# A change to a kernel

A Trainium2 kernel in raw Bass. Each change is traced through the code before it is run; then its result is given, and at the end why.

## The inputs

From the reference program:

~~~python
kernel_name = 'mk_decoder_postln_d1_seqx_r4_1eff5d'
~~~

The reference program's inputs, by name, type and shape:

~~~text
x: float32 [64, 256, 256]
ctx_1024: float32 [64, 120, 256]
L0_attn_W_in: float32 [1064, 256]
L0_attn_conv_w: float32 [544, 1, 4]
L0_attn_conv_b: float32 [544]
L0_attn_dt_bias: float32 [8]
L0_attn_A_log: float32 [8]
L0_attn_D: float32 [8]
L0_attn_norm_w: float32 [512]
L0_attn_W_out: float32 [256, 512]
L0_xattn_ln_m_w: float32 [256]
L0_xattn_ln_m_b: float32 [256]
L0_xattn_ln_l_w: float32 [256]
L0_xattn_ln_l_b: float32 [256]
L0_xattn_Wq: float32 [256, 512]
L0_xattn_Wkv: float32 [256, 1024]
L0_xattn_Wout: float32 [512, 256]
L0_ffn_cn_w1: float32 [256, 256]
L0_ffn_cn_b1: float32 [256]
L0_ffn_cn_w2: float32 [256, 128]
L0_ffn_cn_b2: float32 [128]
L0_ffn_cn_w3: float32 [128, 64]
L0_ffn_cn_b3: float32 [64]
L0_ffn_cn_w4: float32 [64, 1]
L0_ffn_cn_b4: float32 [1]
L0_ffn_gc_w1: float32 [256, 128]
L0_ffn_gc_b1: float32 [128]
L0_ffn_gc_w2: float32 [128, 64]
L0_ffn_gc_b2: float32 [64]
L0_ffn_gc_w3: float32 [64, 1]
L0_ffn_gc_b3: float32 [1]
L0_ffn_adaptive_range: float32 [1]
~~~

## The kernel

This version passes the check below. Parts that the changes do not touch are left out, as marked.

~~~python
from functools import partial
class Token:
    def __init__(self, sem, value):
        self.sem, self.value = sem, value
class Lane:
    def __init__(self, program, stage, engine, sem):
        self.program, self.stage, self.engine, self.sem, self.count = program, stage, engine, sem, 0
    def __call__(self, build, *args, after=(), signal=True, by=1, sem=None, ns=None, table=None, **kw):
        if sem is None and signal:
            self.count += by
            done = Token(self.sem, self.count)
        else:
            done = sem
        self.program.append((self.stage, self.engine, [t for t in after if t], partial(build, *args, **kw),
                             done, by, ns or duration(self.engine, args, kw), table))
        return done
class Stage:
    def __init__(self, program, name, sems):
        self.pe, self.act, self.dve, self.pool, self.sp = (
            Lane(program, name, e, s) for e, s in zip(("pe", "act", "dve", "pool", "sp"), sems))
def duration(engine, args, kw):
    shapes = [tuple(a.shape) for a in list(args) + list(kw.values()) if hasattr(a, "shape")]
# ... lines 23 to 42 left out
    def __init__(self, ap):
        self.ap, self.freed = ap, []
class Ring:
    def __init__(self, banks):
        self.banks, self.n = banks, 0
    def next(self):
        self.n += 1
        return self.banks[(self.n - 1) % len(self.banks)]
def order(program):
    HOP, SWITCH = 100, 1300
# ... lines 53 to 64 left out
    def when(t):
        for value, time in reached.get(id(t.sem), ()):
            if value >= t.value:
                return time
        return None
# ... lines 70 to 94 left out
        stage, engine, after, build, done, by, ns, table = program[i]
# ... lines 96 to 121 left out
ROW_B, ROW_DT, ROW_C, TAIL = 0, 32, 64, 80
def decoder_layer(nc, x, xT, ctx_in, par_in, w_in, w_out, wq, wkv, wo, cw1, cw2, cw3, cw4, gw1, gw2, gw3, out):
# ... lines 124 to 126 left out
    ALU, ACT, AX = mybir.AluOpType, mybir.ActivationFunctionType, mybir.AxisListType
    NSEQ, L, D = x.shape
    J = ctx_in.shape[1]
    P = 128
    KT = D // P
    TT = L // P
    H, HD, NS = 8, 64, 16
    DI = H * HD
    CT = DI // P
    NK = J + L
    JT = [(0, J)] + [(J + P * t, P) for t in range(TT)]
    TRI = L + P
    EPS = 1e-5
# ... lines 140 to 142 left out
    with es:
        def sb(name, shape, dt=F32):
            return es.enter_context(nc.sbuf_tensor(name, shape, dt))
        def sem(name):
            return es.enter_context(nc.semaphore(name))
        par = sb("par", [P, NPAR])
        def prm(name, i=0, rows=slice(0, P)):
            a = cols[name][0] + i
            return par[rows, a:a + 1]
        WIN = 2 * DI + TAIL
        w_in_hi, w_in_lo = sb("w_in_hi", [P, KT, WIN], F32R), sb("w_in_lo", [P, KT, WIN], F32R)
        wq_hi, wq_lo = sb("wq_hi", [P, KT, DI], F32R), sb("wq_lo", [P, KT, DI], F32R)
        wkv_hi, wkv_lo = sb("wkv_hi", [P, KT, 2 * DI], F32R), sb("wkv_lo", [P, KT, 2 * DI], F32R)
        w_out_sb, wo_sb = sb("w_out_sb", [P, CT, D]), sb("wo_sb", [P, CT, D])
        cw1_sb, cw2_sb = sb("cw1_sb", [P, KT, D]), sb("cw2_sb", [P, KT, P])
        cw3_sb, cw4_sb = sb("cw3_sb", [P, HD]), sb("cw4_sb", [P, 1])
        cw4_row = sb("cw4_row", [P, P])
        gw1_sb, gw2_sb = sb("gw1_sb", [P, KT, P]), sb("gw2_sb", [P, HD])
        gw3_sb, gw3_row = sb("gw3_sb", [P, 1]), sb("gw3_row", [P, P])
        ident, ones = sb("ident", [P, P]), sb("ones", [P, L])
# ... lines 163 to 165 left out
        minus_half = sb("minus_half", [P, TT])
        half_b4, half_g3 = sb("half_b4", [P, 1]), sb("half_g3", [P, 1])
        sign = sb("sign", [P, 1])
        tf_gain, gf_gain, c_base = sb("tf_gain", [P, 1]), sb("gf_gain", [P, 1]), sb("c_base", [P, 1])
        xT_sb, x_sb = sb("xT_sb", [P, 2, KT, L]), sb("x_sb", [P, 2, TT, D])
        ctx_sb = sb("ctx_sb", [P, 2, D])
        out_sb = sb("out_sb", [P, 2, TT, D])
        x_hi, x_lo = sb("x_hi", [P, KT, L], F32R), sb("x_lo", [P, KT, L], F32R)
        u, th = sb("u", [P, CT + 1, L]), sb("th", [P, CT + 1, L])
        xc, gate = sb("xc", [P, CT, L]), sb("gate", [P, CT, L])
        Bz, Cz = sb("Bz", [P, L]), sb("Cz", [P, L])
        dt_a, dt_e = sb("dt_a", [P, L]), sb("dt_e", [P, L])
# ... lines 178 to 181 left out
        G = sb("G", [P, TRI])
        Lm = sb("Lm", [P, H, TRI])
        xdt = sb("xdt", [P, TT, DI])
        g = sb("g", [P, CT, L])
        yD, sq = u[:, 0:CT, :], th[:, 0:CT, :]
        ms, rms = sb("ms", [P, TT]), sb("rms", [P, TT])
        x1_pre, x1 = sb("x1_pre", [P, TT, D]), sb("x1", [P, 2, TT, D])
        ctx_n, x1_n = sb("ctx_n", [P, D]), sb("x1_n", [P, TT, D])
        kv, kv_hi, kv_lo = sb("kv", [P, KT, NK]), sb("kv_hi", [P, KT, NK], F32R), sb("kv_lo", [P, KT, NK], F32R)
        qT = sb("qT", [P, CT, L])
        kz = sb("kz", [P, H, NK])
        V = sb("V", [P, len(JT), DI])
        NP = 4
        prob, psum_row, prow_inv = sb("prob", [P, NP, NK]), sb("psum_row", [P, NP]), sb("prow_inv", [P, NP])
        nmax = sb("nmax", [P, NP])
        probT = sb("probT", [P, NP, len(JT), L])
        oT = sb("oT", [P, CT, L])
        x2 = sb("x2", [P, TT, D])
        x2T = sb("x2T", [P, 2, KT, L])
        x2sum = sb("x2sum", [P, 2, KT])
        f_cur = sb("f_cur", [P, 2, KT, L])
        h1, h2, h3 = sb("h1", [P, KT, L]), sb("h2", [P, L]), sb("h3", [P, L])
        t4, cpl, tw = sb("t4", [P, L]), sb("cpl", [P, L]), sb("tw", [P, KT, L])
        g1, g2, tg = sb("g1", [P, 1]), sb("g2", [P, 1]), sb("tg", [P, 1])
        f_sum = tw
# ... lines 207 to 210 left out
                    sb(f"rs_{n}", [P, TT])) for n in ("mix", "ctx", "lat", "att", "ffn")}
        banks = [Bank(es.enter_context(nc.psum_tensor(f"bank{i}", [P, 512], F32))) for i in range(8)]
        ring_a, ring_b, ring_c = Ring(banks[0:2]), Ring(banks[2:5]), Ring(banks[5:8])
        program = []
        def stage(name):
            return Stage(program, name, [sem(f"{name}_{e}") for e in ("pe", "act", "dve", "pool", "sp")])
        S = stage("setup")
        M, MS, MD, MY = stage("mixer"), stage("mixer_silu"), stage("mixer_decay"), stage("mixer_y")
        X, XS, XN, XT, XV = (stage("attn"), stage("attn_scores"), stage("attn_norm"), stage("attn_turn"),
                             stage("attn_values"))
        F, LD, ST = stage("ffn"), stage("load"), stage("store")
        s_par, s_w = sem("s_par"), sem("s_w")
        s_x, s_ctx, s_out = ([sem(f"{n}{i}") for i in range(2)] for n in ("s_x", "s_ctx", "s_out"))
        mm, tr = nc.tensor.matmul, nc.tensor.transpose
        act = nc.scalar.activation
        ts, tt, stt, cp = (nc.vector.tensor_scalar, nc.vector.tensor_tensor,
                           nc.vector.scalar_tensor_tensor, nc.vector.tensor_copy)
        pts, ptt = nc.gpsimd.tensor_scalar, nc.gpsimd.tensor_tensor
        T = {}
        def tok(name, s):
            return T.get((name, s))
        loaded = [0]
        def load_w(dst, src):
            loaded[0] += 16
            return LD.sp(nc.sync.dma_start, dst, src, sem=Token(s_w, loaded[0]), by=16)
# ... lines 236 to 242 left out
        def load_ctx(s):
            i, k = s % 2, s // 2 + 1
            T["ctx_in", s] = LD.sp(nc.sync.dma_start, ctx_sb[0:J, i, :], ctx_in[s], by=16, sem=Token(s_ctx[i], 16 * k),
                                   after=[tok("ctx_used", s - 2)])
        load_w(w_raw[:, :, :], w_in.rearrange("(k p) n -> p k n", p=P))
        load_seq(0)
        for dst, src in ((wq_raw[:, :, :], wq.rearrange("(k p) n -> p k n", p=P)),
                         (wkv_raw[:, :, :], wkv.rearrange("(k p) n -> p k n", p=P)),
                         (w_out_sb[:, :, :], w_out.rearrange("(k p) n -> p k n", p=P)),
                         (wo_sb[:, :, :], wo.rearrange("(k p) n -> p k n", p=P)),
                         (cw1_sb[:, :, :], cw1.rearrange("(k p) n -> p k n", p=P)),
                         (cw2_sb[:, :, :], cw2.rearrange("(k p) n -> p k n", p=P)),
# ... lines 255 to 264 left out
        for c0 in (0, L):
# ... lines 266 to 303 left out
        def norm_stats(st, name, src, rows, ntile, after):
            stats, mv, ve, rs = stat[name]
            for i in range(ntile):
                t = st.dve(nc.vector.bn_stats, stats[0:rows, i, :], src[i], after=after)
            for i in range(ntile):
                t = st.dve(nc.vector.bn_aggr, mv[0:rows, i, :], stats[0:rows, i, :], after=[t])
            t = st.pool(pts, ve[0:rows, 0:ntile], mv[0:rows, 0:ntile, 1], EPS, None, ALU.add, after=[t])
            t = st.pool(ptt, rs[0:rows, 0:ntile], ve[0:rows, 0:ntile], minus_half[0:rows, 0:ntile], ALU.pow, after=[t])
            return t, [mv[0:rows, i, 0:1] for i in range(ntile)], [rs[0:rows, i:i + 1] for i in range(ntile)]
        def product3(st, dst, w_hi, w_lo, x_hi_, x_lo_, after, x_is_rhs=True):
            n = 0
            for k in range(KT):
                for w_, x_ in ((w_hi[k], x_hi_[k]), (w_lo[k], x_hi_[k]), (w_hi[k], x_lo_[k])):
                    a, b = (w_, x_) if x_is_rhs else (x_, w_)
                    n += 1
                    t = st.pe(mm, dst, a, b, start=n == 1, stop=n == 3 * KT, signal=n == 3 * KT,
                              after=after if n == 1 else ())
            return t
        def project(dst, c0, n, after):
            return product3(M, dst, [w_in_hi[:, k, c0:c0 + n] for k in range(KT)],
                            [w_in_lo[:, k, c0:c0 + n] for k in range(KT)],
                            [x_hi[:, k, :] for k in range(KT)], [x_lo[:, k, :] for k in range(KT)], after)
        def conv(s, src, c, rows, ready_):
            return M.act(act, u[0:rows, c, :], src, ACT.Identity, scale=prm("conv_w", 4 * c + 3, slice(0, rows)),
                         bias=prm("conv_b", c, slice(0, rows)), after=[ready_, tok("conv", s - 1), tok("g", s - 1)])
        def taps(src, c, rows, after):
            for d in (1, 2, 3):
                after = [M.dve(stt, u[0:rows, c, d:L], src[:, 0:L - d], prm("conv_w", 4 * c + 3 - d, slice(0, rows)),
                               u[0:rows, c, d:L], ALU.mult, ALU.add, after=after)]
            return after[0]
        def mixer_head(s):
            i = s % 2
            hi_ok = M.act(act, x_hi[:, :, :], xT_sb[:, i, :, :], ACT.Copy,
                          after=[tok("x_in", s), tok("in_proj", s - 1)])
            lo_ok = M.dve(tt, x_lo[:, :, :], xT_sb[:, i, :, :], x_hi[:, :, :].bitcast(F32), ALU.subtract, after=[hi_ok])
            T["xT_used", s] = lo_ok
            T["x_split", s] = [hi_ok, lo_ok]
            b = ring_c.next()
            p_ok = project(b.ap[0:TAIL, 0:L], 2 * DI, TAIL, b.freed + T["setup"] + [hi_ok, lo_ok])
            c_ok = conv(s, b.ap[0:TAIL, 0:L], CT, TAIL, p_ok)
            u_ok = taps(b.ap[0:TAIL, 0:L], CT, TAIL, [c_ok])
            a_ok = M.dve(ts, dt_a[ROW_DT:ROW_DT + H, :], b.ap[ROW_DT:ROW_DT + H, 0:L],
                         prm("dt_bias", 0, slice(ROW_DT, ROW_DT + H)), None, ALU.add,
                         after=[p_ok, tok("dt", s - 1)])
            T["dt_a", s] = a_ok
            b.freed = [a_ok]
            t_ok = MS.act(act, th[0:TAIL, CT, :], u[0:TAIL, CT, :], ACT.Tanh, after=[u_ok, tok("BC", s - 1)])
            MS.dve(stt, Bz[0:NS, :], th[0:NS, CT, :], 1.0, u[0:NS, CT, :], ALU.add, ALU.mult,
                  after=[t_ok, tok("CB", s - 1)])
            T["BC", s] = MS.dve(stt, Cz[0:NS, :], th[ROW_C:ROW_C + NS, CT, :], 1.0, u[ROW_C:ROW_C + NS, CT, :],
                               ALU.add, ALU.mult)
        def mixer_front(s):
            for j in range(CT // 2):
                b = ring_a.next()
                aps = [b.ap[:, 0:L], b.ap[:, L:2 * L]]
                after = b.freed + T["x_split", s]
                for e in range(2):
                    p_ok = project(aps[e], (2 * j + e) * P, P, after)
                    after = []
                c_ok = [conv(s, aps[e], 2 * j + e, P, p_ok) for e in range(2)]
                u_ok = [taps(aps[e], 2 * j + e, P, c_ok) for e in range(2)]
                b.freed = [u_ok[1]]
                t_ok = MS.act(act, th[:, 2 * j:2 * j + 2, :], u[:, 2 * j:2 * j + 2, :], ACT.Tanh, after=u_ok + [tok("ms", s - 1)])
                T["xc", s] = MS.dve(stt, xc[:, 2 * j:2 * j + 2, :], th[:, 2 * j:2 * j + 2, :], 1.0,
                                   u[:, 2 * j:2 * j + 2, :], ALU.add, ALU.mult, after=[t_ok, tok("xc_used", s - 1)])
            T["conv", s] = T["xc", s]
        def mixer_softplus(s):
            r = slice(ROW_DT, ROW_DT + H)
            n_ok = M.dve(stt, dt_e[r, :], dt_a[r, :], -1.0, dt_a[r, :], ALU.mult, ALU.min, after=[T["dt_a", s]])
            e_ok = M.act(act, dt_e[r, :], dt_e[r, :], ACT.Exp, table="exp", after=[n_ok])
            l_ok = M.act(act, dt_e[r, :], dt_e[r, :], ACT.Ln, table="ln", bias=ones[r, 0:1], after=[e_ok])
            T["ln", s] = l_ok
        def mixer_cum(s):
            r = slice(ROW_DT, ROW_DT + H)
            d_ok = M.dve(stt, dc[r, :], dt_a[r, :], 0.0, dt_e[r, :], ALU.max, ALU.add,
                         after=[T["ln", s], tok("dc_used", s - 1)])
            T["dt", s] = d_ok
            a_ok = M.dve(ts, dt_e[r, :], dc[r, :], a_neg[r, :], None, ALU.mult, after=[d_ok])
            c_ok = M.dve(nc.vector.tensor_tensor_scan, dc[0:H, :], ones[r, :], dt_e[r, :], 0.0, ALU.mult, ALU.add,
                         after=[a_ok])
            t = M.pool(pts, c_parts[0:H, :], dc[0:H, :], 1.0, None, ALU.mult, after=[c_ok, tok("parts_used", s - 1)])
            t = M.pool(ptt, c_rest[0:H, :], dc[0:H, :], c_parts[0:H, :], ALU.subtract, after=[t])
            t = M.pool(pts, c_mid[0:H, :], c_rest[0:H, :], 1.0, None, ALU.mult, after=[t])
            M.dve(cp, c_parts[32:32 + H, :], c_rest[0:H, :], after=[t])
            T["parts", s] = M.dve(tt, c_parts[64:64 + H, :], c_rest[0:H, :], c_mid[0:H, :], ALU.subtract)
            T["cum", s] = c_ok
        def mixer_back(s):
            for j in range(CT // 2):
                b = ring_c.next()
                after = b.freed
                for e in range(2):
                    p_ok = project(b.ap[:, e * L:(e + 1) * L], DI + (2 * j + e) * P, P, after)
                    after = []
                flat = b.ap[:, :].rearrange("p (e t) -> p e t", e=2)
                t_ok = MS.act(act, th[:, 2 * j:2 * j + 2, :], flat, ACT.Tanh, after=[p_ok, T["xc", s]])
                g_ok = MS.dve(stt, gate[:, 2 * j:2 * j + 2, :], th[:, 2 * j:2 * j + 2, :], 1.0, flat, ALU.add, ALU.mult,
                             after=[t_ok, tok("gate_used", s - 1)])
                b.freed = [g_ok]
            T["gate", s] = g_ok
            T["in_proj", s] = p_ok
            b = ring_c.next()
            for i in range(TT):
                t = M.pe(tr, b.ap[:, i * 64:i * 64 + 40], dc[0:40, i * P:(i + 1) * P], ident[0:40, 0:40],
# ... lines 407 to 443 left out
            def y_pair(q, lm_ok):
# ... lines 445 to 452 left out
                y_ok = MY.dve(stt, yD[:, q, :], xc[:, q, :], prm("D", q), b.ap[:, 0:L], ALU.mult, ALU.add,
                             after=[t])
                b.freed = [y_ok]
                T["xc_used", s] = y_ok
                g_ok = MY.pool(ptt, g[:, q, :], yD[:, q, :], gate[:, q, :], ALU.mult,
                              after=[y_ok, tok("gate", s), tok("out_proj", s - 1)])
                T["gate_used", s] = T["g", s] = g_ok
                return g_ok, MY.act(act, sq[:, q, :], g[:, q, :], ACT.Square, after=[g_ok, tok("gate", s)])
            lm_ok = {}
            for q in range(CT + 2):
# ... lines 463 to 490 left out
            n_t, mean, rstd = norm_stats(M, "mix", [x1_pre[:, i, :] for i in range(TT)], P, TT, [t])
            for i in range(TT):
                t = M.dve(ts, x1[:, s % 2, i, :], x1_pre[:, i, :], mean[i], rstd[i], ALU.subtract, ALU.mult,
                          after=[n_t, tok("x1_used", s - 2)])
            T["x1", s] = t
            n_t, mean, rstd = norm_stats(M, "lat", [x1[:, s % 2, i, :] for i in range(TT)], P, TT, [T["x1", s]])
            for i in range(TT):
                t = M.dve(ts, x1_n[:, i, :], x1[:, s % 2, i, :], mean[i], rstd[i], ALU.subtract, ALU.mult,
                          after=[n_t, tok("x1T", s - 1)])
            T["x1_n", s] = t
        def attn_context(s):
            i2 = s % 2
            n_t, mean, rstd = norm_stats(X, "ctx", [ctx_sb[0:J, i2, :]], J, 1, [tok("ctx_in", s)])
            t = X.dve(ts, ctx_n[0:J, :], ctx_sb[0:J, i2, :], mean[0], rstd[0], ALU.subtract, ALU.mult,
                      after=[n_t, tok("ctxT", s - 1)])
            T["ctx_used", s] = t
            b = ring_b.next()
            for k in range(KT):
                c_ok = X.pe(tr, b.ap[:, k * J:(k + 1) * J], ctx_n[0:J, k * P:(k + 1) * P], ident[0:J, 0:J],
                            after=b.freed + [t] + T["setup"])
            T["ctxT", s] = c_ok
            for k in range(KT):
                kv_c = X.act(act, kv[:, k, 0:J], b.ap[:, k * J:(k + 1) * J], ACT.Identity, scale=prm("ln_m_w", k),
                             bias=prm("ln_m_b", k), after=[c_ok, tok("kv_used", s - 1)])
            b.freed = [kv_c]
            T["kv_c", s] = kv_c
# ... lines 517 to 570 left out
        def attn_back(s):
            NU, LAG = H * TT, 3
# ... lines 573 to 617 left out
            for n in range(NU + LAG + 2):
# ... lines 619 to 622 left out
                if n - LAG - 1 >= 0 and (n - LAG - 1) % 4 == 3:
                    o_ok = values((n - LAG - 1) // 4)
            b = ring_b.next()
            for i in range(TT):
                for c in range(CT):
                    t = XV.pe(mm, b.ap[:, i * D:(i + 1) * D], oT[:, c, i * P:(i + 1) * P], wo_sb[:, c, :], start=c == 0,
                             stop=c == CT - 1, signal=c == CT - 1, after=b.freed + [o_ok] if i == 0 and c == 0 else ())
            T["wo", s] = t
            t = XV.dve(tt, x2[:, :, :], b.ap[:, :].rearrange("p (i d) -> p i d", i=TT), x1[:, s % 2, :, :], ALU.add,
                      after=[t, tok("x2T_pe", s - 1)])
            b.freed = [t]
            T["x1_used", s] = t
            T["x2_pre", s] = t
        def ffn(s):
            i2 = s % 2
            n_t, mean, rstd = norm_stats(F, "att", [x2[:, i, :] for i in range(TT)], P, TT, [T["x2_pre", s]])
            for i in range(TT):
                t = F.dve(ts, x2[:, i, :], x2[:, i, :], mean[i], rstd[i], ALU.subtract, ALU.mult,
                          after=[n_t, tok("x2T_pe", s - 1)])
            b = ring_c.next()
            for k in range(KT):
                for i in range(TT):
                    t_ok = F.pe(tr, b.ap[:, k * L + i * P:k * L + (i + 1) * P], x2[:, i, k * P:(k + 1) * P], ident[:, :],
                                after=b.freed + [t])
            T["x2T_pe", s] = t_ok
            for k in range(KT):
                t = F.act(act, x2T[:, s % 2, k, :], b.ap[:, k * L:(k + 1) * L], ACT.Copy,
                          accum_out=x2sum[:, s % 2, k:k + 1], after=[t_ok, tok("x2T_used", s - 2)])
            b.freed = [t]
            T["x2T", s] = t
            ready_ = T["x2T", s]
            def glob():
                b = ring_c.next()
                for k in range(KT):
                    t = F.pe(mm, b.ap[:, 0:1], gw1_sb[:, k, :], x2sum[:, i2, k:k + 1], start=k == 0, stop=k == KT - 1,
                             signal=k == KT - 1, after=b.freed + [ready_])
                t = F.act(act, g1[:, :], b.ap[:, 0:1], ACT.Gelu, table="gelu", bias=prm("gc_b1"), scale=1.0 / L,
                          after=[t, tok("g1_used", s - 1)])
                b.freed = [t]
                yield
                b = ring_c.next()
                t = F.pe(mm, b.ap[0:HD, 0:1], gw2_sb[:, :], g1[:, :], start=True, stop=True, after=b.freed + [t])
                T["g1_used", s] = t
                t = F.act(act, g2[0:HD, :], b.ap[0:HD, 0:1], ACT.Gelu, table="gelu", bias=prm("gc_b2", 0, slice(0, HD)),
                          after=[t, tok("g2_used", s - 1)])
                b.freed = [t]
                yield
                b = ring_c.next()
                t = F.pe(mm, b.ap[:, 0:1], gw3_row[:, :], g2[:, :], start=True, stop=True, after=b.freed + [t])
                T["g2_used", s] = t
                t = F.act(act, tg[:, :], b.ap[:, 0:1], ACT.Tanh, bias=half_g3[:, :], scale=0.5, after=[t, tok("base", s - 1)])
                b.freed = [t]
                T["base", s] = F.dve(stt, c_cyc[:, :], tg[:, :], gf_gain[:, :], c_base[:, :], ALU.mult, ALU.add,
                                     after=[t, tok("cycles", s - 1)])
            gen = glob()
            cur = x2T[:, i2, :, :]
            for cyc in range(3):
                b = ring_c.next()
                for m in range(KT):
                    for k in range(KT):
                        t = F.pe(mm, b.ap[:, m * L:(m + 1) * L], cw1_sb[:, k, m * P:(m + 1) * P], cur[:, k, :],
                                 start=k == 0, stop=k == KT - 1, signal=k == KT - 1,
                                 after=b.freed + [ready_] if m == 0 and k == 0 else ())
                for m in range(KT):
                    a = F.act(act, h1[:, m, :], b.ap[:, m * L:(m + 1) * L], ACT.Gelu, table="gelu", bias=prm("cn_b1", m), after=[t])
                b.freed = [a]
                if cyc == 0:
                    next(gen)
                b = ring_c.next()
                for k in range(KT):
                    t = F.pe(mm, b.ap[:, 0:L], cw2_sb[:, k, :], h1[:, k, :], start=k == 0, stop=k == KT - 1,
                             signal=k == KT - 1, after=b.freed + [a] if k == 0 else ())
                a = F.act(act, h2[:, :], b.ap[:, 0:L], ACT.Gelu, table="gelu", bias=prm("cn_b2"), after=[t])
                b.freed = [a]
                if cyc == 0:
                    next(gen)
                b = ring_c.next()
                t = F.pe(mm, b.ap[0:HD, 0:L], cw3_sb[:, :], h2[:, :], start=True, stop=True, after=b.freed + [a])
                a = F.act(act, h3[0:HD, :], b.ap[0:HD, 0:L], ACT.Gelu, table="gelu", bias=prm("cn_b3", 0, slice(0, HD)), after=[t])
                b.freed = [a]
                for _ in gen if cyc == 0 else ():
                    pass
                b = ring_c.next()
                t = F.pe(mm, b.ap[:, 0:L], cw4_row[:, :], h3[:, :], start=True, stop=True, after=b.freed + [a])
                a = F.act(act, t4[:, :], b.ap[:, 0:L], ACT.Tanh, bias=half_b4[:, :], scale=0.5, after=[t])
                b.freed = [a]
                c_ok = F.dve(ts, cpl[:, :], t4[:, :], tf_gain[:, :], c_cyc[:, :], ALU.mult, ALU.add, after=[a, T["base", s]])
                w_ok = F.dve(tt, tw[:, :, :], cur, cpl[:, :].unsqueeze(1).broadcast_to([P, KT, L]), ALU.mult, after=[c_ok])
                nxt = f_cur[:, cyc % 2, :, :]
                F.dve(tt, nxt[:, 0, :], cur[:, 0, :], tw[:, 1, :], ALU.add, after=[w_ok, tok("fsum", s - 1)])
                ready_ = F.dve(tt, nxt[:, 1, :], cur[:, 1, :], tw[:, 0, :], ALU.subtract)
                cur = nxt
            T["cycles", s] = c_ok
            f_ok = F.dve(tt, f_sum[:, :, :], cur, x2T[:, i2, :, :], ALU.add, after=[ready_, tok("fsumT", s - 1)])
            T["fsum", s] = T["x2T_used", s] = f_ok
            b = ring_c.next()
            for i in range(TT):
                for k in range(KT):
                    t = F.pe(tr, b.ap[:, i * D + k * P:i * D + (k + 1) * P], f_sum[:, k, i * P:(i + 1) * P], ident[:, :],
                             after=b.freed + [f_ok])
            T["fsumT", s] = t
            n_t, mean, rstd = norm_stats(F, "ffn", [b.ap[:, i * D:(i + 1) * D] for i in range(TT)], P, TT, [t])
            stored = Token(s_out[i2], 16 * (s // 2)) if s >= 2 else None
            for i in range(TT):
                t = F.dve(ts, out_sb[:, i2, i, :], b.ap[:, i * D:(i + 1) * D], mean[i], rstd[i], ALU.subtract, ALU.mult,
                          after=[n_t, stored])
            b.freed = [t]
            ST.sp(nc.sync.dma_start, out[s].rearrange("(i p) d -> p i d", p=P), out_sb[:, i2, :, :], by=16,
                  sem=Token(s_out[i2], 16 * (s // 2 + 1)), after=[t])
        c_cyc = sb("c_cyc", [P, 1])
        mixer_head(0)
        mixer_softplus(0)
        for p in range(NSEQ + 2):
# ... lines 736 to 746 left out
            if 1 <= p <= NSEQ:
                attn_back(p - 1)
            if p < NSEQ:
                attn_context(p)
                mixer_back(p)
            if p + 1 < NSEQ:
                mixer_head(p + 1)
                mixer_softplus(p + 1)
        queues = order(program)
        def play(name, engine):
            passed = {}
            for _, _, after, build, done, by, _, _ in queues[name]:
# ... lines 759 to 766 left out
                if done is not None:
                    ins.then_inc(done.sem, by)
        block = es.enter_context(nc.Block())
        @block.tensor
        def _(e):
            play("pe", e)
        @block.scalar
        def _(e):
            play("act", e)
        @block.vector
        def _(e):
            play("dve", e)
        @block.gpsimd
        def _(e):
            play("pool", e)
        @block.sync
        def _(e):
            play("sp", e)
            for i in range(2):
                n = (NSEQ + 1 - i) // 2
                if n:
                    e.wait_ge(s_out[i], 16 * n)
def kernel(**inputs):
    import numpy as np
# ... lines 791 to 794 left out
    P, DI, NS, H, HD = 128, 512, 16, 8, 64
# ... lines 796 to 837 left out
    dram = [nc.dram_tensor(f"in_{k}", v.shape, mybir.dt.float32, kind="ExternalInput").ap() for k, v in arrays.items()]
    result = nc.dram_tensor("result", x.shape, mybir.dt.float32, kind="ExternalOutput").ap()
# ... lines 840 to 843 left out
~~~

## The check

Each version is built for the chip and then run in the instruction-level simulator with its race detector on. The run must end, and the outputs must be finite and agree with the reference within bounds. A version can fail by a data race, a semaphore race, a deadlock, NaN or inf, wrong values, a read of memory that it has not written, or a refusal by the build. The simulator fills memory that was never written with NaN and refuses most reads of bytes that still belong to an earlier tile.

## Change 1, to the kernel above

~~~diff
--- before.py
+++ after.py
@@ -1,4 +1,5 @@
 from functools import partial
+from itertools import zip_longest
 class Token:
     def __init__(self, sem, value):
         self.sem, self.value = sem, value
@@ -183,7 +184,7 @@
         Lm = sb("Lm", [P, H, TRI])
         xdt = sb("xdt", [P, TT, DI])
         g = sb("g", [P, CT, L])
-        yD, sq = u[:, 0:CT, :], th[:, 0:CT, :]
+        yD, sq = xc, gate
         ms, rms = sb("ms", [P, TT]), sb("rms", [P, TT])
         x1_pre, x1 = sb("x1_pre", [P, TT, D]), sb("x1", [P, 2, TT, D])
         ctx_n, x1_n = sb("ctx_n", [P, D]), sb("x1_n", [P, TT, D])
@@ -197,9 +198,9 @@
         probT = sb("probT", [P, NP, len(JT), L])
         oT = sb("oT", [P, CT, L])
         x2 = sb("x2", [P, TT, D])
-        x2T = sb("x2T", [P, 2, KT, L])
-        x2sum = sb("x2sum", [P, 2, KT])
-        f_cur = sb("f_cur", [P, 2, KT, L])
+        x2T = sb("x2T", [P, KT, L])
+        x2sum = sb("x2sum", [P, KT, TT])
+        f_cur = sb("f_cur", [P, KT, L])
         h1, h2, h3 = sb("h1", [P, KT, L]), sb("h2", [P, L]), sb("h3", [P, L])
         t4, cpl, tw = sb("t4", [P, L]), sb("cpl", [P, L]), sb("tw", [P, KT, L])
         g1, g2, tg = sb("g1", [P, 1]), sb("g2", [P, 1]), sb("tg", [P, 1])
@@ -215,10 +216,11 @@
         def stage(name):
             return Stage(program, name, [sem(f"{name}_{e}") for e in ("pe", "act", "dve", "pool", "sp")])
         S = stage("setup")
-        M, MS, MD, MY = stage("mixer"), stage("mixer_silu"), stage("mixer_decay"), stage("mixer_y")
+        I, M, MS, MD, MY = stage("mixer_in"), stage("mixer"), stage("mixer_silu"), stage("mixer_decay"), stage("mixer_y")
         X, XS, XN, XT, XV = (stage("attn"), stage("attn_scores"), stage("attn_norm"), stage("attn_turn"),
                              stage("attn_values"))
-        F, LD, ST = stage("ffn"), stage("load"), stage("store")
+        F = [stage(f"ffn{i}") for i in range(TT)]
+        LD, ST = stage("load"), stage("store")
         s_par, s_w = sem("s_par"), sem("s_w")
         s_x, s_ctx, s_out = ([sem(f"{n}{i}") for i in range(2)] for n in ("s_x", "s_ctx", "s_out"))
         mm, tr = nc.tensor.matmul, nc.tensor.transpose
@@ -301,15 +303,17 @@
         w_ready = dv(ts, gw3_row[0:HD, :], ones[0:HD, 0:P], gw3_sb[0:HD, :], None, ALU.mult)
         ready = [w_ready] + consts
         T["setup"] = ready
-        def norm_stats(st, name, src, rows, ntile, after):
+        def norm_stats(st, name, src, rows, after, first=0):
             stats, mv, ve, rs = stat[name]
-            for i in range(ntile):
-                t = st.dve(nc.vector.bn_stats, stats[0:rows, i, :], src[i], after=after)
-            for i in range(ntile):
+            tiles = range(first, first + len(src))
+            c = slice(first, first + len(src))
+            for i, a in zip(tiles, src):
+                t = st.dve(nc.vector.bn_stats, stats[0:rows, i, :], a, after=after)
+            for i in tiles:
                 t = st.dve(nc.vector.bn_aggr, mv[0:rows, i, :], stats[0:rows, i, :], after=[t])
-            t = st.pool(pts, ve[0:rows, 0:ntile], mv[0:rows, 0:ntile, 1], EPS, None, ALU.add, after=[t])
-            t = st.pool(ptt, rs[0:rows, 0:ntile], ve[0:rows, 0:ntile], minus_half[0:rows, 0:ntile], ALU.pow, after=[t])
-            return t, [mv[0:rows, i, 0:1] for i in range(ntile)], [rs[0:rows, i:i + 1] for i in range(ntile)]
+            t = st.pool(pts, ve[0:rows, c], mv[0:rows, c, 1], EPS, None, ALU.add, after=[t])
+            t = st.pool(ptt, rs[0:rows, c], ve[0:rows, c], minus_half[0:rows, c], ALU.pow, after=[t])
+            return t, [mv[0:rows, i, 0:1] for i in tiles], [rs[0:rows, i:i + 1] for i in tiles]
         def product3(st, dst, w_hi, w_lo, x_hi_, x_lo_, after, x_is_rhs=True):
             n = 0
             for k in range(KT):
@@ -320,29 +324,29 @@
                               after=after if n == 1 else ())
             return t
         def project(dst, c0, n, after):
-            return product3(M, dst, [w_in_hi[:, k, c0:c0 + n] for k in range(KT)],
+            return product3(I, dst, [w_in_hi[:, k, c0:c0 + n] for k in range(KT)],
                             [w_in_lo[:, k, c0:c0 + n] for k in range(KT)],
                             [x_hi[:, k, :] for k in range(KT)], [x_lo[:, k, :] for k in range(KT)], after)
         def conv(s, src, c, rows, ready_):
-            return M.act(act, u[0:rows, c, :], src, ACT.Identity, scale=prm("conv_w", 4 * c + 3, slice(0, rows)),
-                         bias=prm("conv_b", c, slice(0, rows)), after=[ready_, tok("conv", s - 1), tok("g", s - 1)])
+            return I.act(act, u[0:rows, c, :], src, ACT.Identity, scale=prm("conv_w", 4 * c + 3, slice(0, rows)),
+                         bias=prm("conv_b", c, slice(0, rows)), after=[ready_, tok("conv", s - 1)])
         def taps(src, c, rows, after):
             for d in (1, 2, 3):
-                after = [M.dve(stt, u[0:rows, c, d:L], src[:, 0:L - d], prm("conv_w", 4 * c + 3 - d, slice(0, rows)),
+                after = [I.dve(stt, u[0:rows, c, d:L], src[:, 0:L - d], prm("conv_w", 4 * c + 3 - d, slice(0, rows)),
                                u[0:rows, c, d:L], ALU.mult, ALU.add, after=after)]
             return after[0]
         def mixer_head(s):
             i = s % 2
-            hi_ok = M.act(act, x_hi[:, :, :], xT_sb[:, i, :, :], ACT.Copy,
+            hi_ok = I.act(act, x_hi[:, :, :], xT_sb[:, i, :, :], ACT.Copy,
                           after=[tok("x_in", s), tok("in_proj", s - 1)])
-            lo_ok = M.dve(tt, x_lo[:, :, :], xT_sb[:, i, :, :], x_hi[:, :, :].bitcast(F32), ALU.subtract, after=[hi_ok])
+            lo_ok = I.dve(tt, x_lo[:, :, :], xT_sb[:, i, :, :], x_hi[:, :, :].bitcast(F32), ALU.subtract, after=[hi_ok])
             T["xT_used", s] = lo_ok
             T["x_split", s] = [hi_ok, lo_ok]
             b = ring_c.next()
             p_ok = project(b.ap[0:TAIL, 0:L], 2 * DI, TAIL, b.freed + T["setup"] + [hi_ok, lo_ok])
             c_ok = conv(s, b.ap[0:TAIL, 0:L], CT, TAIL, p_ok)
             u_ok = taps(b.ap[0:TAIL, 0:L], CT, TAIL, [c_ok])
-            a_ok = M.dve(ts, dt_a[ROW_DT:ROW_DT + H, :], b.ap[ROW_DT:ROW_DT + H, 0:L],
+            a_ok = I.dve(ts, dt_a[ROW_DT:ROW_DT + H, :], b.ap[ROW_DT:ROW_DT + H, 0:L],
                          prm("dt_bias", 0, slice(ROW_DT, ROW_DT + H)), None, ALU.add,
                          after=[p_ok, tok("dt", s - 1)])
             T["dt_a", s] = a_ok
@@ -354,7 +358,7 @@
                                ALU.add, ALU.mult)
         def mixer_front(s):
             for j in range(CT // 2):
-                b = ring_a.next()
+                b = ring_c.next()
                 aps = [b.ap[:, 0:L], b.ap[:, L:2 * L]]
                 after = b.freed + T["x_split", s]
                 for e in range(2):
@@ -363,10 +367,23 @@
                 c_ok = [conv(s, aps[e], 2 * j + e, P, p_ok) for e in range(2)]
                 u_ok = [taps(aps[e], 2 * j + e, P, c_ok) for e in range(2)]
                 b.freed = [u_ok[1]]
-                t_ok = MS.act(act, th[:, 2 * j:2 * j + 2, :], u[:, 2 * j:2 * j + 2, :], ACT.Tanh, after=u_ok + [tok("ms", s - 1)])
+                t_ok = MS.act(act, th[:, 2 * j:2 * j + 2, :], u[:, 2 * j:2 * j + 2, :], ACT.Tanh, after=u_ok + [tok("gate", s - 1)])
                 T["xc", s] = MS.dve(stt, xc[:, 2 * j:2 * j + 2, :], th[:, 2 * j:2 * j + 2, :], 1.0,
                                    u[:, 2 * j:2 * j + 2, :], ALU.add, ALU.mult, after=[t_ok, tok("xc_used", s - 1)])
             T["conv", s] = T["xc", s]
+            for j in range(CT // 2):
+                b = ring_c.next()
+                after = b.freed
+                for e in range(2):
+                    p_ok = project(b.ap[:, e * L:(e + 1) * L], DI + (2 * j + e) * P, P, after)
+                    after = []
+                flat = b.ap[:, :].rearrange("p (e t) -> p e t", e=2)
+                t_ok = MS.act(act, th[:, 2 * j:2 * j + 2, :], flat, ACT.Tanh, after=[p_ok, T["xc", s]])
+                g_ok = MS.dve(stt, gate[:, 2 * j:2 * j + 2, :], th[:, 2 * j:2 * j + 2, :], 1.0, flat, ALU.add, ALU.mult,
+                             after=[t_ok, tok("ms", s - 1)])
+                b.freed = [g_ok]
+            T["gate", s] = g_ok
+            T["in_proj", s] = p_ok
         def mixer_softplus(s):
             r = slice(ROW_DT, ROW_DT + H)
             n_ok = M.dve(stt, dt_e[r, :], dt_a[r, :], -1.0, dt_a[r, :], ALU.mult, ALU.min, after=[T["dt_a", s]])
@@ -388,19 +405,6 @@
             T["parts", s] = M.dve(tt, c_parts[64:64 + H, :], c_rest[0:H, :], c_mid[0:H, :], ALU.subtract)
             T["cum", s] = c_ok
         def mixer_back(s):
-            for j in range(CT // 2):
-                b = ring_c.next()
-                after = b.freed
-                for e in range(2):
-                    p_ok = project(b.ap[:, e * L:(e + 1) * L], DI + (2 * j + e) * P, P, after)
-                    after = []
-                flat = b.ap[:, :].rearrange("p (e t) -> p e t", e=2)
-                t_ok = MS.act(act, th[:, 2 * j:2 * j + 2, :], flat, ACT.Tanh, after=[p_ok, T["xc", s]])
-                g_ok = MS.dve(stt, gate[:, 2 * j:2 * j + 2, :], th[:, 2 * j:2 * j + 2, :], 1.0, flat, ALU.add, ALU.mult,
-                             after=[t_ok, tok("gate_used", s - 1)])
-                b.freed = [g_ok]
-            T["gate", s] = g_ok
-            T["in_proj", s] = p_ok
             b = ring_c.next()
             for i in range(TT):
                 t = M.pe(tr, b.ap[:, i * 64:i * 64 + 40], dc[0:40, i * P:(i + 1) * P], ident[0:40, 0:40],
@@ -453,10 +457,9 @@
                 y_ok = MY.dve(stt, yD[:, q, :], xc[:, q, :], prm("D", q), b.ap[:, 0:L], ALU.mult, ALU.add,
                              after=[t])
                 b.freed = [y_ok]
-                T["xc_used", s] = y_ok
                 g_ok = MY.pool(ptt, g[:, q, :], yD[:, q, :], gate[:, q, :], ALU.mult,
                               after=[y_ok, tok("gate", s), tok("out_proj", s - 1)])
-                T["gate_used", s] = T["g", s] = g_ok
+                T["xc_used", s] = g_ok
                 return g_ok, MY.act(act, sq[:, q, :], g[:, q, :], ACT.Square, after=[g_ok, tok("gate", s)])
             lm_ok = {}
             for q in range(CT + 2):
@@ -488,19 +491,19 @@
                           ALU.mult, ALU.add, after=[r_ok, o_ok])
             b2.freed = [t]
             T["x_used", s] = t
-            n_t, mean, rstd = norm_stats(M, "mix", [x1_pre[:, i, :] for i in range(TT)], P, TT, [t])
+            n_t, mean, rstd = norm_stats(M, "mix", [x1_pre[:, i, :] for i in range(TT)], P, [t])
             for i in range(TT):
                 t = M.dve(ts, x1[:, s % 2, i, :], x1_pre[:, i, :], mean[i], rstd[i], ALU.subtract, ALU.mult,
                           after=[n_t, tok("x1_used", s - 2)])
             T["x1", s] = t
-            n_t, mean, rstd = norm_stats(M, "lat", [x1[:, s % 2, i, :] for i in range(TT)], P, TT, [T["x1", s]])
+            n_t, mean, rstd = norm_stats(M, "lat", [x1[:, s % 2, i, :] for i in range(TT)], P, [T["x1", s]])
             for i in range(TT):
                 t = M.dve(ts, x1_n[:, i, :], x1[:, s % 2, i, :], mean[i], rstd[i], ALU.subtract, ALU.mult,
                           after=[n_t, tok("x1T", s - 1)])
             T["x1_n", s] = t
         def attn_context(s):
             i2 = s % 2
-            n_t, mean, rstd = norm_stats(X, "ctx", [ctx_sb[0:J, i2, :]], J, 1, [tok("ctx_in", s)])
+            n_t, mean, rstd = norm_stats(X, "ctx", [ctx_sb[0:J, i2, :]], J, [tok("ctx_in", s)])
             t = X.dve(ts, ctx_n[0:J, :], ctx_sb[0:J, i2, :], mean[0], rstd[0], ALU.subtract, ALU.mult,
                       after=[n_t, tok("ctxT", s - 1)])
             T["ctx_used", s] = t
@@ -622,113 +625,121 @@
                     turn(n - LAG)
                 if n - LAG - 1 >= 0 and (n - LAG - 1) % 4 == 3:
                     o_ok = values((n - LAG - 1) // 4)
-            b = ring_b.next()
             for i in range(TT):
+                b = ring_b.next()
                 for c in range(CT):
-                    t = XV.pe(mm, b.ap[:, i * D:(i + 1) * D], oT[:, c, i * P:(i + 1) * P], wo_sb[:, c, :], start=c == 0,
-                             stop=c == CT - 1, signal=c == CT - 1, after=b.freed + [o_ok] if i == 0 and c == 0 else ())
+                    t = XV.pe(mm, b.ap[:, 0:D], oT[:, c, i * P:(i + 1) * P], wo_sb[:, c, :], start=c == 0,
+                             stop=c == CT - 1, signal=c == CT - 1, after=b.freed + [o_ok] if c == 0 else ())
+                T["x2_pre", s, i] = XV.dve(tt, x2[:, i, :], b.ap[:, 0:D], x1[:, s % 2, i, :], ALU.add,
+                                           after=[t, T.get(("x2T_pe", s - 1, i))])
+                b.freed = [T["x2_pre", s, i]]
             T["wo", s] = t
-            t = XV.dve(tt, x2[:, :, :], b.ap[:, :].rearrange("p (i d) -> p i d", i=TT), x1[:, s % 2, :, :], ALU.add,
-                      after=[t, tok("x2T_pe", s - 1)])
-            b.freed = [t]
-            T["x1_used", s] = t
-            T["x2_pre", s] = t
+            T["x1_used", s] = T["x2_pre", s, TT - 1]
         def ffn(s):
             i2 = s % 2
-            n_t, mean, rstd = norm_stats(F, "att", [x2[:, i, :] for i in range(TT)], P, TT, [T["x2_pre", s]])
-            for i in range(TT):
-                t = F.dve(ts, x2[:, i, :], x2[:, i, :], mean[i], rstd[i], ALU.subtract, ALU.mult,
-                          after=[n_t, tok("x2T_pe", s - 1)])
-            b = ring_c.next()
-            for k in range(KT):
-                for i in range(TT):
-                    t_ok = F.pe(tr, b.ap[:, k * L + i * P:k * L + (i + 1) * P], x2[:, i, k * P:(k + 1) * P], ident[:, :],
-                                after=b.freed + [t])
-            T["x2T_pe", s] = t_ok
-            for k in range(KT):
-                t = F.act(act, x2T[:, s % 2, k, :], b.ap[:, k * L:(k + 1) * L], ACT.Copy,
-                          accum_out=x2sum[:, s % 2, k:k + 1], after=[t_ok, tok("x2T_used", s - 2)])
-            b.freed = [t]
-            T["x2T", s] = t
-            ready_ = T["x2T", s]
+            x2T_ok, base = {}, {}
             def glob():
-                b = ring_c.next()
+                st, b = F[TT - 1], banks[TT - 1]
                 for k in range(KT):
-                    t = F.pe(mm, b.ap[:, 0:1], gw1_sb[:, k, :], x2sum[:, i2, k:k + 1], start=k == 0, stop=k == KT - 1,
-                             signal=k == KT - 1, after=b.freed + [ready_])
-                t = F.act(act, g1[:, :], b.ap[:, 0:1], ACT.Gelu, table="gelu", bias=prm("gc_b1"), scale=1.0 / L,
-                          after=[t, tok("g1_used", s - 1)])
+                    for i in range(TT):
+                        t = st.pe(mm, b.ap[:, 0:1], gw1_sb[:, k, :], x2sum[:, k, i:i + 1], start=k + i == 0,
+                                  stop=k + i == KT + TT - 2, signal=k + i == KT + TT - 2,
+                                  after=b.freed + [x2T_ok[n] for n in range(TT)])
+                T["x2sum_used", s] = t
+                t = st.act(act, g1[:, :], b.ap[:, 0:1], ACT.Gelu, table="gelu", bias=prm("gc_b1"), scale=1.0 / L,
+                           after=[t, tok("g1_used", s - 1)])
                 b.freed = [t]
                 yield
-                b = ring_c.next()
-                t = F.pe(mm, b.ap[0:HD, 0:1], gw2_sb[:, :], g1[:, :], start=True, stop=True, after=b.freed + [t])
+                t = st.pe(mm, b.ap[0:HD, 0:1], gw2_sb[:, :], g1[:, :], start=True, stop=True, after=b.freed + [t])
                 T["g1_used", s] = t
-                t = F.act(act, g2[0:HD, :], b.ap[0:HD, 0:1], ACT.Gelu, table="gelu", bias=prm("gc_b2", 0, slice(0, HD)),
-                          after=[t, tok("g2_used", s - 1)])
+                t = st.act(act, g2[0:HD, :], b.ap[0:HD, 0:1], ACT.Gelu, table="gelu", bias=prm("gc_b2", 0, slice(0, HD)),
+                           after=[t, tok("g2_used", s - 1)])
                 b.freed = [t]
                 yield
-                b = ring_c.next()
-                t = F.pe(mm, b.ap[:, 0:1], gw3_row[:, :], g2[:, :], start=True, stop=True, after=b.freed + [t])
+                t = st.pe(mm, b.ap[:, 0:1], gw3_row[:, :], g2[:, :], start=True, stop=True, after=b.freed + [t])
                 T["g2_used", s] = t
-                t = F.act(act, tg[:, :], b.ap[:, 0:1], ACT.Tanh, bias=half_g3[:, :], scale=0.5, after=[t, tok("base", s - 1)])
+                t = st.act(act, tg[:, :], b.ap[:, 0:1], ACT.Tanh, bias=half_g3[:, :], scale=0.5, after=[t, tok("base", s - 1)])
                 b.freed = [t]
-                T["base", s] = F.dve(stt, c_cyc[:, :], tg[:, :], gf_gain[:, :], c_base[:, :], ALU.mult, ALU.add,
-                                     after=[t, tok("cycles", s - 1)])
-            gen = glob()
-            cur = x2T[:, i2, :, :]
-            for cyc in range(3):
-                b = ring_c.next()
-                for m in range(KT):
+                T["base", s] = st.dve(stt, c_cyc[:, :], tg[:, :], gf_gain[:, :], c_base[:, :], ALU.mult, ALU.add,
+                                      after=[t] + [T.get(("cycles", s - 1, n)) for n in range(TT)])
+                yield
+            def chain(i, gen):
+                st, b = F[i], banks[i]
+                cols_ = slice(i * P, (i + 1) * P)
+                n_t, mean, rstd = norm_stats(st, "att", [x2[:, i, :]], P, [T["x2_pre", s, i]], first=i)
+                t = st.dve(ts, x2[:, i, :], x2[:, i, :], mean[0], rstd[0], ALU.subtract, ALU.mult, after=[n_t])
+                yield
+                for k in range(KT):
+                    t_ok = st.pe(tr, b.ap[:, k * P:(k + 1) * P], x2[:, i, k * P:(k + 1) * P], ident[:, :],
+                                 after=b.freed + [t])
+                T["x2T_pe", s, i] = t_ok
+                for k in range(KT):
+                    t = st.act(act, x2T[:, k, cols_], b.ap[:, k * P:(k + 1) * P], ACT.Copy,
+                               accum_out=x2sum[:, k, i:i + 1],
+                               after=[t_ok, T.get(("fsum", s - 1, i)), tok("x2sum_used", s - 1)])
+                b.freed = [t]
+                x2T_ok[i] = ready_ = t
+                yield
+                cur, nxt = x2T[:, :, cols_], f_cur[:, :, cols_]
+                for cyc in range(3):
+                    for m in range(KT):
+                        for k in range(KT):
+                            t = st.pe(mm, b.ap[:, m * P:(m + 1) * P], cw1_sb[:, k, m * P:(m + 1) * P], cur[:, k, :],
+                                      start=k == 0, stop=k == KT - 1, signal=k == KT - 1,
+                                      after=b.freed + [ready_] if m == 0 and k == 0 else ())
+                    for m in range(KT):
+                        a = st.act(act, h1[:, m, cols_], b.ap[:, m * P:(m + 1) * P], ACT.Gelu, table="gelu",
+                                   bias=prm("cn_b1", m), after=[t])
+                    b.freed = [a]
+                    yield
+                    for _ in zip(gen, (0,)) if cyc == 0 else ():
+                        pass
                     for k in range(KT):
-                        t = F.pe(mm, b.ap[:, m * L:(m + 1) * L], cw1_sb[:, k, m * P:(m + 1) * P], cur[:, k, :],
-                                 start=k == 0, stop=k == KT - 1, signal=k == KT - 1,
-                                 after=b.freed + [ready_] if m == 0 and k == 0 else ())
-                for m in range(KT):
-                    a = F.act(act, h1[:, m, :], b.ap[:, m * L:(m + 1) * L], ACT.Gelu, table="gelu", bias=prm("cn_b1", m), after=[t])
-                b.freed = [a]
-                if cyc == 0:
-                    next(gen)
-                b = ring_c.next()
+                        t = st.pe(mm, b.ap[:, 0:P], cw2_sb[:, k, :], h1[:, k, cols_], start=k == 0, stop=k == KT - 1,
+                                  signal=k == KT - 1, after=b.freed + [a] if k == 0 else ())
+                    a = st.act(act, h2[:, cols_], b.ap[:, 0:P], ACT.Gelu, table="gelu", bias=prm("cn_b2"), after=[t])
+                    b.freed = [a]
+                    yield
+                    for _ in zip(gen, (0,)) if cyc == 0 else ():
+                        pass
+                    t = st.pe(mm, b.ap[0:HD, 0:P], cw3_sb[:, :], h2[:, cols_], start=True, stop=True, after=b.freed + [a])
+                    a = st.act(act, h3[0:HD, cols_], b.ap[0:HD, 0:P], ACT.Gelu, table="gelu",
+                               bias=prm("cn_b3", 0, slice(0, HD)), after=[t])
+                    b.freed = [a]
+                    yield
+                    for _ in gen if cyc == 0 else ():
+                        pass
+                    t = st.pe(mm, b.ap[:, 0:P], cw4_row[:, :], h3[:, cols_], start=True, stop=True, after=b.freed + [a])
+                    a = st.act(act, t4[:, cols_], b.ap[:, 0:P], ACT.Tanh, bias=half_b4[:, :], scale=0.5, after=[t])
+                    b.freed = [a]
+                    yield
+                    c_ok = st.dve(ts, cpl[:, cols_], t4[:, cols_], tf_gain[:, :], c_cyc[:, :], ALU.mult, ALU.add,
+                                  after=[a, T["base", s]])
+                    w_ok = st.dve(tt, tw[:, :, cols_], cur, cpl[:, cols_].unsqueeze(1).broadcast_to([P, KT, P]), ALU.mult,
+                                  after=[c_ok, T.get(("fsumT", s - 1, i))])
+                    st.dve(tt, nxt[:, 0, :], cur[:, 0, :], tw[:, 1, cols_], ALU.add, after=[w_ok])
+                    ready_ = st.dve(tt, nxt[:, 1, :], cur[:, 1, :], tw[:, 0, cols_], ALU.subtract)
+                    cur = nxt
+                    yield
+                T["cycles", s, i] = c_ok
+                f_ok = st.dve(tt, f_sum[:, :, cols_], cur, x2T[:, :, cols_], ALU.add, after=[ready_])
+                T["fsum", s, i] = f_ok
+                yield
                 for k in range(KT):
-                    t = F.pe(mm, b.ap[:, 0:L], cw2_sb[:, k, :], h1[:, k, :], start=k == 0, stop=k == KT - 1,
-                             signal=k == KT - 1, after=b.freed + [a] if k == 0 else ())
-                a = F.act(act, h2[:, :], b.ap[:, 0:L], ACT.Gelu, table="gelu", bias=prm("cn_b2"), after=[t])
-                b.freed = [a]
-                if cyc == 0:
-                    next(gen)
-                b = ring_c.next()
-                t = F.pe(mm, b.ap[0:HD, 0:L], cw3_sb[:, :], h2[:, :], start=True, stop=True, after=b.freed + [a])
-                a = F.act(act, h3[0:HD, :], b.ap[0:HD, 0:L], ACT.Gelu, table="gelu", bias=prm("cn_b3", 0, slice(0, HD)), after=[t])
-                b.freed = [a]
-                for _ in gen if cyc == 0 else ():
-                    pass
-                b = ring_c.next()
-                t = F.pe(mm, b.ap[:, 0:L], cw4_row[:, :], h3[:, :], start=True, stop=True, after=b.freed + [a])
-                a = F.act(act, t4[:, :], b.ap[:, 0:L], ACT.Tanh, bias=half_b4[:, :], scale=0.5, after=[t])
-                b.freed = [a]
-                c_ok = F.dve(ts, cpl[:, :], t4[:, :], tf_gain[:, :], c_cyc[:, :], ALU.mult, ALU.add, after=[a, T["base", s]])
-                w_ok = F.dve(tt, tw[:, :, :], cur, cpl[:, :].unsqueeze(1).broadcast_to([P, KT, L]), ALU.mult, after=[c_ok])
-                nxt = f_cur[:, cyc % 2, :, :]
-                F.dve(tt, nxt[:, 0, :], cur[:, 0, :], tw[:, 1, :], ALU.add, after=[w_ok, tok("fsum", s - 1)])
-                ready_ = F.dve(tt, nxt[:, 1, :], cur[:, 1, :], tw[:, 0, :], ALU.subtract)
-                cur = nxt
-            T["cycles", s] = c_ok
-            f_ok = F.dve(tt, f_sum[:, :, :], cur, x2T[:, i2, :, :], ALU.add, after=[ready_, tok("fsumT", s - 1)])
-            T["fsum", s] = T["x2T_used", s] = f_ok
-            b = ring_c.next()
-            for i in range(TT):
-                for k in range(KT):
-                    t = F.pe(tr, b.ap[:, i * D + k * P:i * D + (k + 1) * P], f_sum[:, k, i * P:(i + 1) * P], ident[:, :],
-                             after=b.freed + [f_ok])
-            T["fsumT", s] = t
-            n_t, mean, rstd = norm_stats(F, "ffn", [b.ap[:, i * D:(i + 1) * D] for i in range(TT)], P, TT, [t])
-            stored = Token(s_out[i2], 16 * (s // 2)) if s >= 2 else None
-            for i in range(TT):
-                t = F.dve(ts, out_sb[:, i2, i, :], b.ap[:, i * D:(i + 1) * D], mean[i], rstd[i], ALU.subtract, ALU.mult,
-                          after=[n_t, stored])
-            b.freed = [t]
+                    t = st.pe(tr, b.ap[:, k * P:(k + 1) * P], f_sum[:, k, cols_], ident[:, :], after=b.freed + [f_ok])
+                T["fsumT", s, i] = t
+                n_t, mean, rstd = norm_stats(st, "ffn", [b.ap[:, 0:D]], P, [t], first=i)
+                stored = Token(s_out[i2], 16 * (s // 2)) if s >= 2 else None
+                t = st.dve(ts, out_sb[:, i2, i, :], b.ap[:, 0:D], mean[0], rstd[0], ALU.subtract, ALU.mult,
+                           after=[n_t, stored])
+                b.freed = [t]
+                T["out", s, i] = t
+                yield
+            gens = [chain(i, glob() if i == TT - 1 else iter(())) for i in range(TT)]
+            for step in zip_longest(*gens[::-1]):
+                pass
             ST.sp(nc.sync.dma_start, out[s].rearrange("(i p) d -> p i d", p=P), out_sb[:, i2, :, :], by=16,
-                  sem=Token(s_out[i2], 16 * (s // 2 + 1)), after=[t])
+                  sem=Token(s_out[i2], 16 * (s // 2 + 1)), after=[T["out", s, i] for i in range(TT)])
         c_cyc = sb("c_cyc", [P, 1])
         mixer_head(0)
         mixer_softplus(0)
@@ -744,11 +755,12 @@
             if p < NSEQ:
                 mixer_front(p)
                 mixer_cum(p)
+            if p < NSEQ:
+                mixer_back(p)
             if 1 <= p <= NSEQ:
                 attn_back(p - 1)
             if p < NSEQ:
                 attn_context(p)
-                mixer_back(p)
             if p + 1 < NSEQ:
                 mixer_head(p + 1)
                 mixer_softplus(p + 1)
~~~

### Trace

1. Hunks in order.
- Import: `zip_longest`.
- Aliases: `yD, sq = xc, gate`, where they were slices of `u` and `th`.
- Buffers: `x2T` and `f_cur` lose their factor of 2, and `x2sum` becomes `[P, KT, TT]`.
- Stages: new `I`, and `F` becomes a list of TT stages.
- `norm_stats`: takes `first` and uses the length of `src`.
- `project`, `conv`, `taps`, `mixer_head`: move from `M` to `I`. `conv` loses `tok("g", s - 1)`.
- `mixer_front`: uses `ring_c` and now holds the gate projections.
- `y_pair`: `xc_used` becomes the pool token.
- `attn_back` tail: one bank per row tile.
- `ffn`: two generators on `banks[i]`, plus `glob` on `banks[TT - 1]`.
- Main loop: `mixer_back(p)` runs before `attn_back(p - 1)`.

2. Sizes. x is [64, 256, 256], so L = 256 and TT = 2, and `b.ap[:, L:2 * L]` fits a bank of 512 fp32. `b.ap[:, i * D:(i + 1) * D]` with TT = 2 fits D = 256, KT = 2. SBUF use falls. The semaphores grow by 10, from about 73, against the 256 on the core, of which some are reserved.

3. Can `y_ok` overwrite `xc[:, q]` while something still needs it? It reads and writes the same elements in one instruction at the same addresses. Its wait is `t`, the y matmul, whose operand `xdt` comes from `xc`. The lines that fill `xdt` are left out (mixer_back), so only the dependence by value can be stated. The pool op reads `yD` after `y_ok`. The next sequence's `xc` write waits `tok("xc_used", s - 1)`, now `g_ok` of the last q, and that pool count covers the earlier q.

4. `sq[:, q, :]` overwrites `gate[:, q, :]` after `g_ok`, the printed reader of that gate slice. The next gate write waits `tok("ms", s - 1)`, the token that used to protect `sq` in `th`. The line setting it is left out, but its role for `sq` is unchanged.

5. Are `u` and `th` still guarded? `u` is read by the Tanh and by the `xc` stt, and `conv` waits `tok("conv", s - 1)`, the last `xc` stt. For column CT, that MS.dve count lies above `T["BC", s - 1]`. `th` is last read by the gate stt, and the front Tanh waits `tok("gate", s - 1)`. The gate Tanh waits `T["xc", s]`. Dropping `tok("g", ...)` removes a wait for data that no longer lives in `u`.

6. Splitting `I` from `M` could break orders that came from sharing a stage.
- Gate projections wait only on `b.freed`, but follow on `I.pe` the ones that waited `x_split` and setup.
- `hi_ok` waits `in_proj` of s-1, the last `I.pe` product.
- The head's `b.freed = [a_ok]` is an `I.dve` count above the taps.
- `dt_a` waits `tok("dt", s - 1)`, `d_ok`, whose count is above `n_ok`, so both readers are covered.
- `n_ok` writes `dt_e`, which the previous scan read. `dt_a` no longer shares a stage with the scan. On `M.dve`, however, the `x1` and norm work of s-1 lies between, and it waits for results derived from the decay sums. That closes through the M queue.
- `M.pe` transposes of `dc` need `dc`, which needs `dt_a`, which needs an `I.pe` product that waited `T["setup"]`.

7. Banks. `mixer_front` takes four `ring_c` banks per call in turn, say 5, 6, 7, 5. Each is fully assigned `b.freed` before the next `next()`, so the fourth waits the first's `u_ok[1]`. Conv reads precede the taps that wait them. Banks 0 and 1 are the same `Bank` objects as in `ring_a`, so any left-out user of `ring_a` shares `freed` with ffn.

8. `norm_stats` with `first=1`: `tiles = range(1, 2)`, `c = slice(1, 2)`, so `ve[:, 1:2]`, `mv[:, 1:2, 1]` and `minus_half[:, 1:2]` are all [P, 1]. The returned lists have one entry and the callers index `[0]`. With `first=0` and two sources the old behaviour returns. Reuse of `rs` for ffn in s+1 comes after `b.freed = [t]` of bank i, and for att after `x2T_pe` of s, which `x2_pre` waits.

9. attn_back tail. i = 0 and i = 1 take different `ring_b` banks. Each group has c = 0..3, starts at c = 0 and signals at c = 3. The DVE add waits `t` and `x2T_pe` of (s-1, i). That key is set in `ffn(s - 1)`, whose call is in left-out lines; the old token had the same need. `x1_used` is the i = 1 add, and its count covers i = 0.

10. Generators. Rounds run chain 1, then chain 0. Round 1 is norm; round 2 transposes and sets `x2T_ok[1]`, then `x2T_ok[0]`; round 3 is cw1 with Gelu. In round 4 chain 1 reaches `zip(gen, (0,))`. `zip` pulls `gen` before the tuple, so after one trip it pulls `gen` a second time: two glob parts run, not one. Does this skip anything? In round 5 the third part runs up to its final `yield`, and the second pull ends it. Round 6's `for _ in gen` is empty. All three parts are emitted, and `T["base", s]` exists in round 5, before `cpl` in round 7. Each part leaves `b.freed = [t]`, and the chain's next matmul waits `b.freed + [a]`. Bank 1 is never overwritten before it is read. Only the timing shifts.

11. glob's sum: (k, i) = (0,0) start, (0,1), (1,0), (1,1) stop and signal, since KT + TT - 2 = 2. It reads all four `x2sum` columns after both `x2T_ok`, and the scale 1/L still fits the total. The accumulation is not interleaved with the chain's groups in bank 1, because both are on stage `F[1]` and the chain is at a closed group. `x2sum` rewrites wait `tok("x2sum_used", s - 1)`.

12. In-place `f_cur`. In cycle 0 `cur` is `x2T`. In cycles 1 and 2 `cur` and `nxt` are the same. `tw` is taken from both halves first; then half 0 uses `tw[:, 1]` and half 1 uses `tw[:, 0]`, and neither reads the other's new half. The cw1 matmul reading `cur` finished before `a`, which `c_ok` waits. `f_sum` aliases `tw` and is written after `ready_`.

13. Across sequences. `x2T` waits `fsum` of (s-1, i), which read `x2T` and `f_cur`; `tw` waits `fsumT` of (s-1, i). `h1`, `h2`, `h3`, `t4` and `cpl` follow from that `fsum` wait. `c_cyc` is rewritten after `cycles` of both chains, and chain 0 waits `T["base", s]` explicitly. The [P, KT, P] broadcast matches `tw[:, :, cols_]`. `out_sb` writes wait `stored`, and the store waits both `out` tokens.

14. Main loop. `mixer_back(p)` needs `x1_used` of p-2, set an iteration before, and `x1T` of p-1, whose setter is left out (attn_front is the likely place, not the moved attn_back). It writes x1 slot p % 2, while `attn_back(p - 1)` reads the other. Bank waits follow the new trace order, so every printed token points backwards and no cycle appears.

15. Weighing. No printed line gives a fault. The double pull of `zip` is an oddity without effect on values. `order` could depend on stage names, which is unseen. The riskiest new access is the overwrite of `xc` and `gate`, closed by `after=[t]`, `after=[g_ok, ...]`, `T["xc_used", s] = g_ok` and `tok("ms", s - 1)`. The forecast is that the version passes.

Verdict before the run: it passes the check (chance of passing: 82 in 100).

### Result

The version passed the check.

## Why change 1 passed

A near version failed with a data race:

~~~text
PsumBankConflict: PSUM bank conflict (core 0): DVE READ(bank3) and the earlier PE WRITE(bank3) both use PSUM bank 3, partitions 0-31, and nothing orders them: the earlier instruction is PE instruction #408 and engine DVE is only synchronized with PE instructions through #404.
Prior Instruction I-574 :  PE Matmult out=[dt.float32@bank3_set+256:[[512, 128], [1, 256]]] in=[dt.float32@wo_sb_set+768:[[1024, 128], [1, 256]], dt.float32@oT_set+896:[[1024, 128], [1, 128]]] start_tensor_calc=False stop_tensor_calc=True tile_size=(128, 128) tile_position=(0, 0)  update:S[attn_values_pe]++1
[cut]
~~~

From that version to this one:

~~~diff
--- before.py
+++ after.py
@@ -626,13 +626,13 @@
                 if n - LAG - 1 >= 0 and (n - LAG - 1) % 4 == 3:
                     o_ok = values((n - LAG - 1) // 4)
-            b = ring_b.next()
             for i in range(TT):
+                b = ring_b.next()
                 for c in range(CT):
-                    t = XV.pe(mm, b.ap[:, i * D:(i + 1) * D], oT[:, c, i * P:(i + 1) * P], wo_sb[:, c, :], start=c == 0,
-                             stop=c == CT - 1, signal=c == CT - 1, after=b.freed + [o_ok] if i == 0 and c == 0 else ())
-                T["x2_pre", s, i] = XV.dve(tt, x2[:, i, :], b.ap[:, i * D:(i + 1) * D], x1[:, s % 2, i, :], ALU.add,
+                    t = XV.pe(mm, b.ap[:, 0:D], oT[:, c, i * P:(i + 1) * P], wo_sb[:, c, :], start=c == 0,
+                             stop=c == CT - 1, signal=c == CT - 1, after=b.freed + [o_ok] if c == 0 else ())
+                T["x2_pre", s, i] = XV.dve(tt, x2[:, i, :], b.ap[:, 0:D], x1[:, s % 2, i, :], ALU.add,
                                            after=[t, T.get(("x2T_pe", s - 1, i))])
+                b.freed = [T["x2_pre", s, i]]
             T["wo", s] = t
-            b.freed = [T["x2_pre", s, TT - 1]]
             T["x1_used", s] = T["x2_pre", s, TT - 1]
         def ffn(s):
~~~

The place that could most easily have broken is the `attn_back` tail. Change 1 splits one add over `x2[:, :, :]` into one add per row tile, so the DVE can read tile 0's result while PE computes tile 1.

The near version kept one bank for both tiles. Its add waited on `t`, that tile's last matmul, while the tile 1 matmuls wrote `b.ap[:, i * D:(i + 1) * D]` with an empty `after`. The message shows this: a DVE read of bank 3 against PE #408, with DVE synchronized only through #404. The write has `bank3_set+256`, `wo_sb_set+768` and `oT_set+896` = 3·256 + 128, which is i = 1, c = 3. Four matmuls back, #404 is likely i = 0, c = 3, and the DVE read is likely the tile 0 add. The columns are disjoint, but the message's rule, like the Trainium skill's PSUM page, goes by bank and partitions, not by address.

The passing version moves `b = ring_b.next()` inside `for i in range(TT):`, so the tiles use different banks of three. `b.freed = [T["x2_pre", s, i]]` and `after=b.freed + [o_ok] if c == 0 else ()` guard each bank's reuse. The kernel before change 1 was protected otherwise: its single add waited for the last matmul of both tiles.

On a chip. No chip run of this version is shown, and a pass in the simulator leaves that open.

The trace in hindsight. The forecast was right. Step 9 holds the deciding fact, "i = 0 and i = 1 take different `ring_b` banks", but does not say what it prevents: a DVE read of tile 0 beside PE writes of tile 1 in one bank. Step 15 ranked the overwrite of `xc` and `gate` as riskiest instead; those aliases held in this run. The recount agrees: 73 semaphores plus 10, four `ring_c` banks per `mixer_front`, four `x2sum` columns, and all three `glob` parts emitted by round 5. Steps 3, 4, 9 and 14 rested partly on left-out lines (the `xdt` fill, the setter of `ms`, the `ffn` call, the setter of `x1T`), and step 15 left `order` open. The pass settles these for the simulator only.

To carry over. When one PSUM reader that waited for all matmuls is split into a reader per tile, check whether the next tile's matmuls still write the same bank and 32-partition quadrant: there disjoint columns do not separate PE from DVE, so each tile needs its own bank or quadrant, or an order such as an explicit wait.
